# A change to a kernel

A Trainium2 kernel in raw Bass for eight cores. Each change is traced through the code before it is run; then its result is given, and at the end why.

## The inputs

From the reference program:

~~~python
kernel_name = 'mk_seq_preln_d1_jaxref_1024_325dd4'
def setup_inputs(seed: int = 0):
    np.random.seed(seed)
    _w = jnp.asarray
    def _L0_attn_setup():
        import jax, jax.numpy as jnp
        import numpy as np
        DIM = 1024
        HEADS = 16
        GROUPS = 4
        DIM_HEAD = 64
        INNER = HEADS * DIM_HEAD
        KV_DIM = 2 * DIM_HEAD * GROUPS
        B, N = (4, 2048)
        EPS = 1e-06
        def _layernorm(x, scale, bias, eps=EPS):
            mu = jnp.mean(x, axis=-1, keepdims=True)
            var = jnp.mean(jnp.square(x - mu), axis=-1, keepdims=True)
            return (x - mu) * jax.lax.rsqrt(var + eps) * scale + bias
        key = jax.random.key(seed)
        ks = jax.random.split(key, 10)
        lecun = lambda k, shape: jax.random.normal(k, shape, jnp.float32) * (1.0 / np.sqrt(shape[0]))
        return {'x': jax.random.normal(ks[0], (B, N, DIM), jnp.float32), 'ln_scale': jnp.ones((DIM,), jnp.float32), 'ln_bias': jnp.zeros((DIM,), jnp.float32), 'Wq': lecun(ks[1], (DIM, INNER)), 'Wkv': lecun(ks[2], (DIM, KV_DIM)), 'qn_scale': jnp.ones((DIM_HEAD,), jnp.float32), 'qn_bias': jnp.zeros((DIM_HEAD,), jnp.float32), 'kn_scale': jnp.ones((DIM_HEAD,), jnp.float32), 'kn_bias': jnp.zeros((DIM_HEAD,), jnp.float32), 'Wout': lecun(ks[3], (INNER, DIM))}
    _L0_attn_in = _L0_attn_setup()
    def _L0_ffn_setup():
        import jax, jax.numpy as jnp
        import numpy as np
        EMBED_DIM = 1024
        HIDDEN = 4 * EMBED_DIM
        BATCH, SEQ = (4, 4096)
        EPS = 1e-05
        def _quant_weight(w):
            s = jnp.clip(jnp.mean(jnp.abs(w)), EPS, None)
            wq = jnp.clip(jnp.round(w / s), -1.0, 1.0) * s
            return w + jax.lax.stop_gradient(wq - w)
        def _quant_act(x):
            scale = 127.0 / jnp.clip(jnp.max(jnp.abs(x), axis=-1, keepdims=True), EPS, None)
            xq = jnp.clip(jnp.round(x * scale), -128.0, 127.0) / scale
            return x + jax.lax.stop_gradient(xq - x)
        def _bitlinear(x, w):
            return jnp.einsum('bsi,oi->bso', _quant_act(x), _quant_weight(w))
        key = jax.random.key(seed)
        k1, k2, k3 = jax.random.split(key, 3)
        x = jax.random.normal(k1, (BATCH, SEQ, EMBED_DIM), dtype=jnp.float32)
        w1 = jax.random.normal(k2, (HIDDEN, EMBED_DIM), dtype=jnp.float32) * (1.0 / np.sqrt(EMBED_DIM))
        w2 = jax.random.normal(k3, (EMBED_DIM, HIDDEN), dtype=jnp.float32) * (1.0 / np.sqrt(HIDDEN))
        return {'x': x, 'w1': w1, 'w2': w2}
    _L0_ffn_in = _L0_ffn_setup()
    _d = {
        "L0_attn_x": _L0_attn_in["x"],
        "L0_attn_ln_scale": _L0_attn_in["ln_scale"],
        "L0_attn_ln_bias": _L0_attn_in["ln_bias"],
        "L0_attn_Wq": _L0_attn_in["Wq"],
        "L0_attn_Wkv": _L0_attn_in["Wkv"],
        "L0_attn_qn_scale": _L0_attn_in["qn_scale"],
        "L0_attn_qn_bias": _L0_attn_in["qn_bias"],
        "L0_attn_kn_scale": _L0_attn_in["kn_scale"],
        "L0_attn_kn_bias": _L0_attn_in["kn_bias"],
        "L0_attn_Wout": _L0_attn_in["Wout"],
        "L0_ffn_w1": _L0_ffn_in["w1"],
        "L0_ffn_w2": _L0_ffn_in["w2"],
    }
    _x0 = _d["L0_attn_x"]
    _d["L0_attn_x"] = jax.random.normal(jax.random.fold_in(jax.random.key(seed), 1), (16, 2048, 1024), dtype=_x0.dtype)
    del _x0
    return _d
~~~

## The kernel

This version passes the check below. Parts that the changes do not touch are left out, as marked.

~~~python
import numpy as np
import ml_dtypes
from contextlib import ExitStack
import concourse.bass as bass
import concourse.mybir as mybir
from concourse.bass_utils import run_bass_kernel_spmd
from concourse.alu_op_type import AluOpType as OP
F32 = mybir.dt.float32
BF16 = mybir.dt.bfloat16
F16 = mybir.dt.float16
F8 = mybir.dt.float8e4
AF = mybir.ActivationFunctionType
AX = mybir.AxisListType
NSEQ, N, D, NH, NG, DH, HID = 2, 2048, 1024, 16, 4, 64, 4096
NT = NSEQ * N // 128
NB = NSEQ * N // 512
RND = 1536.0
TABLES = "natural_log_exp_and_others"
SLOTS = {"SG": 6, "SH": 4, "LK": 8, "LX": 4, "LAO": 2, "OUT": 4, "SPL": 4}
DMA = ("CONST", "SG", "SH", "LK", "LX", "LAO", "AOS", "OUT", "SPL", "LXT", "WRO", "WRQ", "WQS", "WOS")
TILES = {1: (0, 2), 2: (2, 6), 3: (6, 10), 4: (10, 14), 5: (14, 18), 6: (18, 22), 7: (22, 26), 8: (26, 32)}
STAGE = {2: 3, 3: 7, 4: 11, 5: 15, 6: 19}
FIRST = 36
PE_JOBS = ("XT", "KV", "KT", "Q", "QT", "AT", "WO", "YT", "F1", "HT", "F2", "WS")
def by_act(m, r):
    return r % 2 == 1 and (m == 1 or r < 10)
def chunk(j):
    return 10 + j if j < 6 else j - 6
class Plan:
    def __init__(self):
        self.order = {e: [] for e in ("pe", "act", "dve", "pool", "sp")}
        self.count = {}
        self.value = {}
        self.bank = {}
        self.due = []
        self.now = 0
    def put(self, engine, kind, *ix):
        name = kind + (str(ix[-1] % SLOTS[kind]) if kind in SLOTS else "")
        self.count[name] = self.count.get(name, 0) + 1
        self.value[(kind, *ix)] = (name, self.count[name] * (16 if kind in DMA else 1))
        self.order[engine].append((kind, *ix))
        if kind in PE_JOBS:
            self.bank[(kind, *ix)] = len(self.bank)
    def at(self, delay, engine, kind, *ix):
        self.due.append((self.now + delay, engine, kind, *ix))
    def flush(self, until=None):
        left = []
        for k, (when, *job) in enumerate(self.due):
            if until is not None and tuple(until) in self.value:
                left = left + self.due[k:]
                break
            if when <= self.now or until is not None:
                self.put(*job)
            else:
                left.append((when, *job))
        self.due = left
    def need(self, *job):
        if job not in self.value:
            self.flush(until=job)
        assert job in self.value, job
def make_plan():
    pl = Plan()
    put, at = pl.put, pl.at
    def lk(b):
        for T in range(4 * b, 4 * b + 4):
            put("sp", "LK", T)
    def bn(b):
        for T in range(4 * b, 4 * b + 4):
            put("dve", "BN", T)
    def x_in(b):
        lk(b)
        bn(b)
    def tick():
        pl.now += 1
        pl.flush()
    def x_norm(b):
        put("act", "RX", b)
        if b < 4:
            put("dve", "NM", b)
        for T in range(4 * b, 4 * b + 4):
            put("act" if b < 4 else "dve", "XN", T)
    def xt(b, j):
        put("pe", "XT", b, j)
        put("act" if b < 4 else "dve", "XTE", b, j)
    def kv(T):
        put("pe", "KV", T)
        put("act", "KVE", T)
        put("pool", "KSQ", T)
        if T % 4:
            put("dve", "KRD", T - 1)
    def k_hat(b):
        if b > 0:
            put("sp", "SPL", b)
        put("dve", "KRD", 4 * b + 3)
        put("act", "RK", b)
        for T in range(4 * b, 4 * b + 4):
            put("pool", "KN", T)
    def kt(b):
        put("pe", "KT", b)
        put("dve", "KTE", b)
    def q(T, h):
        if T >= 2:
            pl.need("QN", T - 2)
        put("pe", "Q", T, h)
        put("dve", "QE", T, h)
        if h == 1:
            put("pool", "QSQ", T)
            at(2, "dve", "QRD", T)
            at(3, "act", "RQ", T)
            at(4, "dve", "QN", T)
    def qt(T):
        pl.need("QN", T)
        put("pe", "QT", T)
        put("dve", "QTE", T)
    def lao(T):
        put("sp", "LAO", T)
    def at_(T):
        put("pe", "AT", T)
        put("dve", "ATE", T)
    def wo(T, h):
        pl.need("LX", T)
        if T and h == 0:
            pl.need("YQ", T - 1)
        put("pe", "WO", T, h)
        put("dve", "WOE", T, h)
        if h == 1:
            put("dve", "BN3", T)
            at(2, "act", "R3", T)
            at(3, "dve", "YQ", T)
    def yt(T):
        pl.need("YQ", T)
        put("pe", "YT", T)
        put("dve", "YTE", T)
    def f1(T, n):
        if T and n == 0:
            pl.need("HQ", T - 1)
        put("pe", "F1", T, n)
        put("dve", "F1E", T, n)
        if n == 7:
            at(1, "act", "GEL", T)
            at(2, "dve", "HQ", T)
    def ht(T, j):
        pl.need("HQ", T)
        put("pe", "HT", T, j)
        put("dve", "HTE", T, j)
    def f2(T, h, k):
        if k == 0:
            put("pe", "F2", T, h)
        else:
            pl.order["pe"].append(("F2+", T, h, k))
        if k == 3:
            put("dve", "F2E", T, h)
            if h == 1:
                put("sp", "OUT", T)
                if T + 4 < NT:
                    at(1, "sp", "LX", T + 4)
    def F1(T):
        return [(2.0, f1, T, n) for n in range(8)]
    def F2(T):
        return [(2.0, f2, T, h, k) for h in (0, 1) for k in range(4)]
    def HT(T):
        return [(0.6, ht, T, j) for j in range(4)]
    def Q(T):
        return [(2.0, q, T, h) for h in (0, 1)]
    def WO(T):
        return [(2.0, wo, T, h) for h in (0, 1)]
    def sg_user(i):
        if i < 2:
            return ("dve", "WKC", i)
        if i < 6:
            return ("pool", "WQC", i - 2)
        if i < 10:
            return ("act", "WOC", i - 6)
        if i < 42:
            m, r = 1 - (i - 10) // 16, (i - 10) % 16
            return ("act", "WA", m, r) if by_act(m, r) else ("dve", "WD", m, r)
        return ("dve", "WT", 0, i - 42)
    def weights(i):
        if i < 58:
            job = sg_user(i)
            if job[1] == "WQC":
                put("dve", "WQM", job[2])
            put(*job)
            if job[1] == "WQC" and job[2] == 3:
                put("sp", "WQS", 0)
            if job[1] == "WOC" and job[2] == 3:
                put("sp", "WOS", 0)
            if i in (25, 41):
                put("pe", "WS", job[2])
                put("dve", "WSE", job[2])
        else:
            put("dve", "WT", 1, i - 58)
        if 6 <= i < 37 or 43 <= i < 53:
            put("sp", "SG", i + 5)
        if 55 <= i < 71:
            put("sp", "SH", i - 55)
    put("pool", "ONES", 0)
    x_in(0)
    put("sp", "CONST", 0)
    x_norm(0)
    put("dve", "BND", 0)
    put("act", "BNA", 0)
# ... lines 203 to 221 left out
    for T in range(4):
# ... lines 223 to 232 left out
    for j in range(4):
        xt(2, j)
    weights(3)
    x_norm(3)
    k_hat(1)
    weights(4)
    weights(5)
    kv(8)
    kv(9)
    kt(1)
    kv(10)
    kv(11)
    put("sp", "SG", 8)
    put("sp", "SG", 9)
    put("sp", "SG", 10)
    xt(3, 0)
    q(0, 0)
    xt(3, 1)
    q(0, 1)
    tick()
    xt(3, 2)
    q(1, 0)
    tick()
    xt(3, 3)
    k_hat(2)
    tick()
    q(1, 1)
    tick()
    kv(12)
    qt(0)
    kv(13)
    tick()
    kt(2)
    q(2, 0)
    kv(14)
    tick()
    q(2, 1)
    kv(15)
    tick()
    qt(1)
    k_hat(3)
    tick()
    q(3, 0)
    tick()
    q(3, 1)
    tick()
    qt(2)
    kt(3)
    lk(4)
    tick()
    tick()
    tick()
    qt(3)
    bn(4)
    stream = 6
    for p in range(NB + 1):
        jobs = []
        if p == 0:
            for b in range(4, 8):
                jobs += [(0.0, x_norm, b)]
                if b < 7:
                    jobs += [(0.0, x_in, b + 1)]
                jobs += [(0.6, xt, b, 0), (0.6, xt, b, 1)]
                if b > 4:
                    jobs += [(0.0, k_hat, b - 1)]
                jobs += [(0.6, xt, b, 2), (0.6, xt, b, 3)]
                if b > 4:
                    jobs += [(0.6, kt, b - 1)]
                jobs += [(2.0, kv, T) for T in range(4 * b, 4 * b + 4)]
            jobs += [(0.0, k_hat, 7)]
        A = 4 * (p + 1)
        if p < 2:
            jobs += [(0.0, put, "sp", "LXT", p + 1)]
            jobs += Q(A) + [(0.6, kt, 7)] * (p == 0) + Q(A + 1) + [(0.6, qt, A)] + Q(A + 2) + [(0.6, qt, A + 1)] + Q(A + 3)
            jobs += [(0.6, qt, A + 2), (0.6, qt, A + 3)]
            if p == 1:
                jobs += [(0.0, put, "sp", "WRO", 1), (0.0, lao, 0), (0.0, lao, 1)]
                jobs += [(0.0, put, "sp", "LX", t) for t in range(4)]
                jobs += [(0.0, None)]
        if p:
            for T in range(*TILES[p]):
                if T == 0:
                    jobs += [(0.6, at_, 0)] + WO(0)
                jobs += [(0.6, yt, T)]
                if T + 1 < NT:
                    jobs += [(0.6, at_, T + 1)] + WO(T + 1)
                stage = STAGE.get(p) == T
                if stage:
                    jobs += [(0.0, put, "sp", "WRQ", p), (0.0, put, "sp", "LXT", p + 1)]
                jobs += F1(T)
                if stage:
                    jobs += HT(T - 1) + Q(A) + Q(A + 1) + Q(A + 2) + [(0.6, qt, A)] + Q(A + 3)
                    jobs += [(0.0, put, "sp", "WRO", p), (0.6, qt, A + 1), (0.6, qt, A + 2)] + F2(T - 1)[:4] + [(0.6, qt, A + 3)]
                    jobs += [(0.0, lao, T + 2)] + F2(T - 1)[4:]
                else:
                    if T + 2 < NT:
                        jobs += [(0.0, lao, T + 2)]
                    if T:
                        jobs += HT(T - 1) + F2(T - 1)
            if p == NB:
                jobs += HT(NT - 1) + F2(NT - 1)
        total = sum(j[0] for j in jobs)
        pos, spent, granted = 0, 0.0, 0.0
        bonus = 5.0
        base = (total - (TILES[p][1] - TILES[p][0]) * bonus if 0 < p < NB else total) / 64
        hold = [k for k, j in enumerate(jobs) if j[1] is None]
        if hold:
            early = sum(j[0] for j in jobs[:hold[0]])
            base, then = early / (FIRST - 4), (total - early - bonus) / (64 - FIRST)
        for k in range(64):
            pl.now += 1
            gelu = any(d[2] == "GEL" and d[0] <= pl.now for d in pl.due)
            pl.flush()
            if hold and k == FIRST:
                jobs.pop(hold[0])
                base, granted = then, spent
            while stream < min(74, 6 + (68 * (64 * p + k)) // (64 + FIRST)):
                weights(stream)
                stream += 1
            granted += base + (bonus if gelu and 0 < p < NB else 0.0)
            mid = spent if 1 < p < NB and k == 0 else (spent + granted) / 2
            last = k == 63
            if p < NB:
                i = 128 * p + 2 * k
                for kt2 in (i, i + 1):
                    put("pe", "S", kt2)
                    put("act", "EXP", kt2)
            while pos < len(jobs) and jobs[pos][1] and spent + jobs[pos][0] / 2 < mid:
                cost, fn, *args = jobs[pos]
                fn(*args)
                spent += cost
                pos += 1
            if p < NB or (p == NB and k == 0):
                for kt2 in (128 * p + 2 * k - 2, 128 * p + 2 * k - 1):
                    if kt2 >= 0:
# ... lines 368 to 370 left out
                        if kt2 % 128 == 127:
                            put("sp", "AOS", kt2 // 128)
            while pos < len(jobs) and jobs[pos][1] and (last or spent + jobs[pos][0] / 2 < granted):
                cost, fn, *args = jobs[pos]
                fn(*args)
                spent += cost
                pos += 1
        assert pos == len(jobs)
# ... lines 379 to 382 left out
    def __init__(self, q, plan, sems):
        self.q, self.plan, self.sems, self.passed = q, plan, sems, {}
    def wait_ge(self, *job):
        name, value = self.plan.value[job]
        if self.passed.get(name, 0) < value:
            self.q.wait_ge(self.sems[name], value)
            self.passed[name] = value
def build_program(detect_races=True):
# ... lines 391 to 394 left out
    x_in = nc.dram_tensor("x", [NSEQ * N, D], F32, kind="ExternalInput").ap()
    wq_in = nc.dram_tensor("wq", [D, D], F32, kind="ExternalInput").ap()
    wkv_in = nc.dram_tensor("wkv", [D, 512], F32, kind="ExternalInput").ap()
    wout_in = nc.dram_tensor("wout", [D, D], F32, kind="ExternalInput").ap()
    w1t_in = nc.dram_tensor("w1t", [D, HID], F32, kind="ExternalInput").ap()
    w2t_in = nc.dram_tensor("w2t", [HID, D], F32, kind="ExternalInput").ap()
    ln2_in = nc.dram_tensor("ln2", [128, 16], F32, kind="ExternalInput").ap()
    qkn_in = nc.dram_tensor("qkn", [128, 4], F32, kind="ExternalInput").ap()
    qkr_in = nc.dram_tensor("qkr", [128, 256], F32, kind="ExternalInput").ap()
    idb_in = nc.dram_tensor("idb", [128, 128], BF16, kind="ExternalInput").ap()
    idh_in = nc.dram_tensor("idh", [128, 128], F16, kind="ExternalInput").ap()
    ones_in = nc.dram_tensor("ones", [128, 128], F32, kind="ExternalInput").ap()
    y_out = nc.dram_tensor("y", [NSEQ * N, D], F32, kind="ExternalOutput").ap()
    scr_x = nc.dram_tensor("scr_x", [NB, 128, 4096], BF16).ap()
    scr_ao = nc.dram_tensor("scr_ao", [NB, 128, 4096], BF16).ap()
    scr_wq = nc.dram_tensor("scr_wq", [128, 8192], BF16).ap()
    scr_wo = nc.dram_tensor("scr_wo", [128, 8192], BF16).ap()
    def sb(name, width, dt):
        return es.enter_context(nc.sbuf_tensor(name, [128, width], dt))[:]
    W1f = sb("W1", 8 * HID, F8)
    W1 = W1f.rearrange("p (c w) -> p c w", w=HID)
    WOB = W1f.bitcast(BF16)[:, 8192:16384]
    W2f = sb("W2", 32 * D, F8)
    W2 = W2f.rearrange("p (c w) -> p c w", w=D)
    WR = sb("WR", 8192, BF16)
    WRc = WR.rearrange("p (c w) -> p c w", w=D)
    K = sb("K", 2 * 2 * N, BF16).rearrange("p (s g n) -> p s g n", s=2, g=2)
    V = sb("V", 2 * 4 * 16 * 65, BF16).rearrange("p (s g k d) -> p s g k d", s=2, g=4, k=16)
    QB = [sb(f"QB{i}", 4096, BF16) for i in range(2)]
    QBc = [a.rearrange("p (c w) -> p c w", w=512) for a in QB]
    WKV = QBc[1]
    Pf = sb("P", 4 * 1024, BF16)
    P = Pf.rearrange("p (k w) -> p k w", w=1024)
    AOf = sb("AO", 4 * 1024, BF16)
    AO = AOf.rearrange("p (t w) -> p t w", w=1024)
    XS = sb("XS", 2 * 1024, F32).rearrange("p (k w) -> p k w", w=1024)
    XSb = XS.rearrange("p k w -> p (k w)").bitcast(BF16)
    AOL = XSb[:, 0:2048].rearrange("p (k w) -> p k w", w=1024)
    AOT = XSb[:, 2048:4096].rearrange("p (k c w) -> p k c w", k=2, c=8)
    XQ = sb("XQ", 1024, F32)
    X2 = sb("X2", 4 * 1024, F32).rearrange("p (k w) -> p k w", w=1024)
    XC = sb("XC", 1024, F32)
    YB = sb("YB", 1024, F32)
    YQ = YB.bitcast(F16)[:, 0:1024]
    YT = YB.bitcast(BF16)[:, 1024:2048].rearrange("p (c w) -> p c w", w=128)
    KR = YB.rearrange("p (k w) -> p k w", w=256)
    KS = XC.rearrange("p (k w) -> p k w", w=256)
    H = sb("H", HID, F32)
    HQ = sb("HQ", HID, F16)
    XN = HQ.bitcast(BF16).rearrange("p (t w) -> p t w", w=1024)
    HT = sb("HT", HID, BF16)
    HTc = HT.rearrange("p (c w) -> p c w", w=128)
    XT = [a.rearrange("p (c w) -> p c w", w=512) for a in (QB[0], HT, Pf, HT, XSb, HT, XSb, HT)]
    SG = [W2f.bitcast(F32)[:, 2048 * k:2048 * k + 2048] for k in range(4)] + \
        [H[:, 2048 * k:2048 * k + 2048] for k in range(2)]
    SH = [SG[4], SG[5], HQ.bitcast(F32), HT.bitcast(F32)]
    XK = [X2[:, k] for k in range(4)] + [W1f.bitcast(F32)[:, 1024 * k:1024 * k + 1024] for k in range(4)]
    QH = sb("QH", 2 * 1024, BF16).rearrange("p (k w) -> p k w", w=1024)
    KH = XC.bitcast(BF16)[:, 1024:2048].rearrange("p (t w) -> p t w", w=256)
# ... lines 454 to 460 left out
    def col(name, width):
        cols[name] = sb("s_" + name, width, F32)
        return cols[name]
# ... lines 464 to 469 left out
    mvx = col("mvx", 2 * NT)
    rx = col("rx", NT)
    nmx = col("nmx", 16)
# ... lines 473 to 487 left out
    PS = es.enter_context(nc.psum_tensor("PS", [128, 2 * 1024], F32))[:].rearrange("p (k w) -> p k w", w=1024)
    PV = es.enter_context(nc.psum_tensor("PV", [128, 1024], F32))[:]
    PA = es.enter_context(nc.psum_tensor("PA", [128, 1024], F32))[:]
    PVr = PV.rearrange("p (r w) -> p r w", w=512)
    def bank(dt, *job):
        k = pl.bank[job] % 2
        return PA[:, 512 * k:512 * k + 512] if dt == F32 else \
            PA.bitcast(dt)[:, 1024 * k:1024 * k + 1024]
    CONSUMER = {"XT": "XTE", "KV": "KVE", "KT": "KTE", "Q": "QE", "QT": "QTE", "AT": "ATE", "WO": "WOE",
                "YT": "YTE", "F1": "F1E", "HT": "HTE", "F2": "F2E", "WS": "WSE"}
    by_bank = {n: job for job, n in pl.bank.items()}
    sems = {name: es.enter_context(nc.semaphore("m_" + name)) for name in pl.count}
    vseq = es.enter_context(nc.semaphore("vseq"))
    aseq = es.enter_context(nc.semaphore("aseq"))
    blk = es.enter_context(nc.Block())
    def stages(T):
        return max([2] + [p + 1 for p in STAGE if STAGE[p] + 2 <= T])
    @blk.sync
    def _(q):
        sp = Queue(q, pl, sems)
        for kind, *ix in pl.order["sp"]:
# ... lines 509 to 512 left out
            elif kind == "SG":
# ... lines 514 to 521 left out
                elif 16 <= i < 42:
                    m, r = 1 - (i - 16) // 16, (i - 16) % 16
                    sp.wait_ge("WA" if by_act(m, r) else "WD", m, r)
                elif i >= 48:
                    sp.wait_ge("WT", 0, i - 48)
# ... lines 527 to 540 left out
            elif kind == "SH":
# ... lines 542 to 547 left out
                    sp.wait_ge("XT", 7, 3)
                else:
                    sp.wait_ge("SPL", 7)
                    sp.wait_ge("KV", 31)
                q.dma_start(out=SH[r % 4].rearrange("p (c w) -> p c w", w=1024),
                            in_=w2t_in[256 * r:256 * r + 256].rearrange("(c p) w -> p c w", p=128)
                            ).then_inc(sems[f"SH{r % 4}"], 16)
            elif kind == "LK":
                T, = ix
                if T >= 8:
                    sp.wait_ge("XN", T // 4 * 4 - 5)
                q.dma_start(out=XK[T % 8], in_=x_in[128 * T:128 * T + 128]).then_inc(sems[f"LK{T % 8}"], 16)
            elif kind == "LX":
                T, = ix
                if T >= 4:
                    sp.wait_ge("OUT", T - 4)
                else:
                    sp.wait_ge("XN", 31)
                q.dma_start(out=X2[:, T % 4], in_=x_in[128 * T:128 * T + 128]).then_inc(sems[f"LX{T % 4}"], 16)
            elif kind == "AOS":
                p, = ix
                sp.wait_ge("NRM", 8 * p + 7)
                q.dma_start(out=scr_ao[p], in_=AOf).then_inc(sems["AOS"], 16)
            elif kind == "LAO":
                T, = ix
# ... lines 573 to 576 left out
                q.dma_start(out=AOL[:, T % 2], in_=scr_ao[T // 4, :, 1024 * (T % 4):1024 * (T % 4) + 1024]
                            ).then_inc(sems[f"LAO{T % 2}"], 16)
            elif kind == "SPL":
                b, = ix
                sp.wait_ge("XTE", b, 3)
                q.dma_start(out=scr_x[b], in_=(None, HT, Pf, HT, XSb, HT, XSb, HT)[b]).then_inc(sems[f"SPL{b % 4}"], 16)
            elif kind == "LXT":
                b, = ix
                sp.wait_ge("SPL", b)
                if b == 1:
                    sp.wait_ge("KV", 31)
# ... lines 588 to 602 left out
            elif kind == "WRQ":
                p, = ix
                sp.wait_ge("WO", STAGE[p] + 1, 1)
                q.dma_start(out=WR, in_=scr_wq).then_inc(sems["WRQ"], 16)
            elif kind == "OUT":
                T, = ix
                sp.wait_ge("F2E", T, 1)
                q.dma_start(out=y_out[128 * T:128 * T + 128], in_=X2[:, T % 4]).then_inc(sems[f"OUT{T % 4}"], 16)
        for T in range(NT - 4, NT):
            sp.wait_ge("OUT", T)
    @blk.tensor
    def _(q):
        pe = Queue(q, pl, sems)
        def free(kind, *ix):
            n = pl.bank[(kind, *ix)]
            if n >= 2:
                was, *wix = by_bank[n - 2]
                pe.wait_ge(CONSUMER[was], *wix)
        q.wait_ge(sems["CONST"], 96)
        for kind, *ix in pl.order["pe"]:
# ... lines 623 to 653 left out
            elif kind == "XT":
                b, j = ix
                free("XT", b, j)
                pe.wait_ge("XN", 4 * b + 3)
                o = bank(BF16, "XT", b, j)
                for c in (0, 1):
# ... lines 660 to 663 left out
            elif kind == "KV":
                T, = ix
# ... lines 666 to 702 left out
            elif kind == "QT":
                T, = ix
# ... lines 705 to 711 left out
            elif kind == "AT":
                T, = ix
# ... lines 714 to 720 left out
            elif kind == "WO":
# ... lines 722 to 726 left out
                for c in range(8):
                    ins = q.matmul(out=o, lhsT=AOT[:, T % 2, c], rhs=WRc[:, c, 512 * h:512 * h + 512],
                                   start=(c == 0), stop=(c == 7))
                ins.then_inc(sems["WO"], 1)
            elif kind == "YT":
                T, = ix
# ... lines 733 to 739 left out
            elif kind == "F1":
# ... lines 741 to 748 left out
                ins.then_inc(sems["F1"], 1)
            elif kind == "HT":
                T, j = ix
                free("HT", T, j)
                pe.wait_ge("HQ", T)
                o = bank(F16, "HT", T, j)
                for c in range(8):
                    ins = q.transpose(out=o[:, 128 * c:128 * c + 128],
                                      in_=HQ[:, 1024 * j + 128 * c:1024 * j + 128 * c + 128], identity=idh)
                ins.then_inc(sems["HT"], 1)
            elif kind in ("F2", "F2+"):
                T, h, k = (*ix, 0) if kind == "F2" else ix
                if k == 0:
                    free("F2", T, h)
                    pe.wait_ge("HTE", T, 3)
                    pe.wait_ge("WT", 1, 15)
                o = bank(F32, "F2", T, h)
                for c in range(8 * k, 8 * k + 8):
                    ins = q.matmul(out=o, lhsT=HTc[:, c], rhs=W2[:, c, 512 * h:512 * h + 512],
                                   start=(c == 0), stop=(c == 31))
                if k == 3:
                    ins.then_inc(sems["F2"], 1)
            elif kind == "WS":
                m, = ix
                free("WS", m)
                pe.wait_ge("WA", m, 15 if m else 9)
                pe.wait_ge("WD", m, 14 if m else 15)
                o = bank(F32, "WS", m)
                q.matmul(out=o[:, 0:16], lhsT=ones, rhs=wsum[:, 16 * m:16 * m + 16],
                         start=True, stop=True).then_inc(sems["WS"], 1)
    @blk.scalar
    def _(q):
        act = Queue(q, pl, sems)
        seq = [0]
        def then(ins):
            ins.then_inc(aseq, 1)
            seq[0] += 1
            q.wait_ge(aseq, seq[0])
        q.preload_act_table_set(TABLES)
        act.wait_ge("ONES", 0)
        for kind, *ix in pl.order["act"]:
            if kind == "EXP":
# ... lines 791 to 794 left out
                act.wait_ge("BNE", 0)
                act.wait_ge("SPL", 2)
                act.wait_ge("KV", 11)
                q.activation(out=P[:, i % 4], in_=PS[:, i % 2], func=AF.Exp, bias=nbnd[:, 0:1],
                             scale=0.125).then_inc(sems["EXP"], 1)
            elif kind == "GEL":
                T, = ix
                q.preload_act_table_set("gelu_and_others")
                act.wait_ge("F1E", T, 7)
                q.activation(out=H, in_=H, func=AF.Gelu).then_inc(sems["GEL"], 1)
                q.preload_act_table_set(TABLES)
            elif kind == "BNA":
                act.wait_ge("BND", 0)
                q.preload_act_table_set("sqrt_and_others")
                q.activation(out=gsum[:, 6:8], in_=gsum[:, 1:3], func=AF.Sqrt).then_inc(sems["BNA"], 1)
                q.preload_act_table_set(TABLES)
            elif kind == "RX":
                b, = ix
                act.wait_ge("BN", 4 * b + 3)
                v = mvx[:, 8 * b:8 * b + 8].rearrange("p (t k) -> p t k", k=2)[:, :, 1]
                o = rx[:, 4 * b:4 * b + 4]
                then(q.activation(out=o, in_=v, func=AF.Ln, bias=cst[:, 0:1], scale=float(1.0 + 1e-6)))
                q.activation(out=o, in_=o, func=AF.Exp, scale=-0.5).then_inc(sems["RX"], 1)
            elif kind == "XN":
                T, = ix
                b, t = divmod(T, 4)
                act.wait_ge("NM", b)
                if b:
                    act.wait_ge("XT", b - 1, 3)
                q.activation(out=XN[:, t], in_=XK[T % 8], func=AF.Identity, bias=nmx[:, T:T + 1],
                             scale=rx[:, T:T + 1]).then_inc(sems["XN"], 1)
            elif kind == "XTE":
                b, j = ix
                act.wait_ge("XT", b, j)
                if j == 0 and b == 3:
                    act.wait_ge("SPL", 1)
                    act.wait_ge("KV", 7)
                o = bank(BF16, "XT", b, j)
                xn = XT[b]
                for k in (0, 1):
                    c = 2 * j + k
                    ins = q.activation(out=xn[:, c], in_=o[:, 512 * k:512 * k + 512], func=AF.Identity,
                                       bias=ln2[:, 8 + c:9 + c], scale=ln2[:, c:c + 1])
                ins.then_inc(sems["XTE"], 1)
            elif kind == "KVE":
                T, = ix
# ... lines 841 to 846 left out
                q.activation(out=V[:, s, :, kt, 0:64], in_=o[:, 256:512].rearrange("p (g d) -> p g d", d=64),
                             func=AF.Copy)
                q.activation(out=KR[:, T % 4], in_=o[:, 0:256], func=AF.Copy).then_inc(sems["KVE"], 1)
            elif kind == "RK":
                b, = ix
                act.wait_ge("KRD", 4 * b + 3)
                o = rk[:, 16 * (b % 2):16 * (b % 2) + 16]
                then(q.activation(out=o, in_=ssk[:, 16 * (b % 2):16 * (b % 2) + 16], func=AF.Ln,
                                  bias=cst[:, 1:2], scale=1.0 / 64))
                q.activation(out=o, in_=o, func=AF.Exp, scale=-0.5).then_inc(sems["RK"], 1)
            elif kind == "RQ":
                T, = ix
                act.wait_ge("QRD", T)
                o = rq[:, 16 * (T % 2):16 * (T % 2) + 16]
                then(q.activation(out=o, in_=ssq[:, 16 * (T % 2):16 * (T % 2) + 16], func=AF.Ln,
                                  bias=cst[:, 1:2], scale=1.0 / 64))
                q.activation(out=o, in_=o, func=AF.Exp, scale=-0.5).then_inc(sems["RQ"], 1)
            elif kind == "R3":
                T, = ix
                act.wait_ge("BN3", T)
                o = r3[:, T:T + 1]
                then(q.activation(out=o, in_=mv3[:, 2 * T + 1:2 * T + 2], func=AF.Ln, bias=cst[:, 2:3]))
                q.activation(out=o, in_=o, func=AF.Exp, scale=-0.5).then_inc(sems["R3"], 1)
            elif kind == "WOC":
                i, = ix
                act.wait_ge("SG", 6 + i)
                q.activation(out=WOB[:, 2048 * i:2048 * i + 2048], in_=SG[i],
                             func=AF.Copy).then_inc(sems["WOC"], 1)
            elif kind == "WA":
                m, r = ix
# ... lines 877 to 879 left out
                q.activation(out=w, in_=w, func=AF.Abs,
                             accum_out=wsum[:, 16 * m + r:16 * m + r + 1]).then_inc(sems["WA"], 1)
    @blk.gpsimd
    def _(q):
        pool = Queue(q, pl, sems)
        for kind, *ix in pl.order["pool"]:
# ... lines 886 to 897 left out
            elif kind == "KSQ":
                T, = ix
                pool.wait_ge("KVE", T)
                if T >= 2:
                    pool.wait_ge("KRD", T - 2)
                q.tensor_tensor(out=KS[:, T % 2], in0=KR[:, T % 4], in1=KR[:, T % 4],
                                op=OP.mult).then_inc(sems["KSQ"], 1)
            elif kind == "KN":
                T, = ix
# ... lines 907 to 916 left out
            elif kind == "QSQ":
                T, = ix
# ... lines 919 to 924 left out
    def _(q):
        dve = Queue(q, pl, sems)
        seq = [0]
        def then(ins):
            ins.then_inc(vseq, 1)
            seq[0] += 1
            q.wait_ge(vseq, seq[0])
        for kind, *ix in pl.order["dve"]:
# ... lines 933 to 967 left out
                                            op0=OP.mult, op1=OP.add))
                q.tensor_scalar(out=nbnd, in0=gsum[:, 0:1], scalar1=-0.125 * 1.02, scalar2=-0.5,
                                op0=OP.mult, op1=OP.add).then_inc(sems["BNE"], 1)
            elif kind == "BN":
                T, = ix
                dve.wait_ge("LK", T)
                if T >= 2:
                    dve.wait_ge("BN", T - 2)
                st = bst[:, T % 2]
                q.bn_stats(out=st[:, 0:6], in_=XK[T % 8][:, 0:512])
                then(q.bn_stats(out=st[:, 6:12], in_=XK[T % 8][:, 512:1024]))
                q.bn_aggr(out=mvx[:, 2 * T:2 * T + 2], in_=st).then_inc(sems["BN"], 1)
            elif kind == "NM":
                b, = ix
                dve.wait_ge("RX", b)
                m = mvx[:, 8 * b:8 * b + 8].rearrange("p (t k) -> p t k", k=2)[:, :, 0]
                q.scalar_tensor_tensor(out=nmx[:, 4 * b:4 * b + 4], in0=m, scalar=-1.0, in1=rx[:, 4 * b:4 * b + 4],
                                       op0=OP.mult, op1=OP.mult).then_inc(sems["NM"], 1)
            elif kind == "XN":
                T, = ix
                b, t = divmod(T, 4)
                dve.wait_ge("RX", b)
                dve.wait_ge("BN", T)
                if b:
                    dve.wait_ge("XT", b - 1, 3)
                q.tensor_scalar(out=XN[:, t], in0=XK[T % 8], scalar1=mvx[:, 2 * T:2 * T + 1],
                                scalar2=rx[:, T:T + 1], op0=OP.subtract, op1=OP.mult).then_inc(sems["XN"], 1)
            elif kind == "XTE":
                b, j = ix
                dve.wait_ge("XT", b, j)
                if j == 0 and b == 4:
                    dve.wait_ge("QN", 3)
                elif j == 0:
                    dve.wait_ge("SPL", b - 2)
                    dve.wait_ge("KV", 4 * b - 5)
                o = bank(BF16, "XT", b, j)
                xn = XT[b]
                for k in (0, 1):
                    c = 2 * j + k
                    ins = q.tensor_scalar(out=xn[:, c], in0=o[:, 512 * k:512 * k + 512], scalar1=ln2[:, c:c + 1],
                                          scalar2=ln2[:, 8 + c:9 + c], op0=OP.mult, op1=OP.add)
                ins.then_inc(sems["XTE"], 1)
            elif kind == "KRD":
                T, = ix
                dve.wait_ge("KSQ", T)
                k = T // 4 % 2 * 16 + T % 4 * 4
                q.tensor_reduce(out=ssk[:, k:k + 4], in_=KS[:, T % 2].rearrange("p (g d) -> p g d", d=64),
                                axis=AX.X, op=OP.add).then_inc(sems["KRD"], 1)
            elif kind == "KTE":
                b, = ix
# ... lines 1018 to 1023 left out
            elif kind == "QE":
# ... lines 1025 to 1028 left out
                if T >= 4:
                    dve.wait_ge("SPL", 6)
                    dve.wait_ge("KV", 27)
                if T >= 12:
                    dve.wait_ge("WO", STAGE[T // 4 - 1] + 1, 1)
                q.tensor_copy(out=XS[:, T % 2, 512 * h:512 * h + 512],
                              in_=bank(F32, "Q", T, h)).then_inc(sems["QE"], 1)
            elif kind == "QRD":
                T, = ix
# ... lines 1038 to 1041 left out
            elif kind == "QN":
                T, = ix
# ... lines 1044 to 1050 left out
            elif kind == "QTE":
                T, = ix
# ... lines 1053 to 1060 left out
            elif kind == "ATE":
                T, = ix
                dve.wait_ge("AT", T)
                dve.wait_ge("QN", 4 * stages(T) + 3)
                if T >= 2:
                    dve.wait_ge("WO", T - 2, 1)
                q.tensor_copy(out=AOT[:, T % 2], in_=bank(BF16, "AT", T).rearrange("p (c w) -> p c w", w=128)
                              ).then_inc(sems["ATE"], 1)
            elif kind == "WOE":
                T, h = ix
                dve.wait_ge("WO", T, h)
                dve.wait_ge("LX", T)
                q.tensor_tensor(out=X2[:, T % 4, 512 * h:512 * h + 512], in0=bank(F32, "WO", T, h),
                                in1=X2[:, T % 4, 512 * h:512 * h + 512], op=OP.add).then_inc(sems["WOE"], 1)
            elif kind == "BN3":
                T, = ix
# ... lines 1077 to 1086 left out
            elif kind == "YQ":
                T, = ix
# ... lines 1089 to 1103 left out
            elif kind == "YTE":
                T, = ix
# ... lines 1106 to 1119 left out
            elif kind == "HQ":
                T, = ix
                dve.wait_ge("GEL", T)
                dve.wait_ge("WSE", 1)
                if T >= 1:
                    dve.wait_ge("HQ", T - 1)
                    dve.wait_ge("HT", T - 1, 3)
                else:
                    dve.wait_ge("XT", 7, 3)
# ... lines 1129 to 1136 left out
            elif kind == "HTE":
                T, j = ix
                dve.wait_ge("HT", T, j)
                if T >= 1:
                    dve.wait_ge("F2", T - 1, 1)
                else:
                    dve.wait_ge("SPL", 7)
                q.tensor_scalar(out=HT[:, 1024 * j:1024 * j + 1024], in0=bank(F16, "HT", T, j), scalar1=-RND,
                                scalar2=None, op0=OP.add).then_inc(sems["HTE"], 1)
            elif kind == "F2E":
                T, h = ix
                dve.wait_ge("F2", T, h)
                dve.wait_ge("HQ", T)
                q.scalar_tensor_tensor(out=X2[:, T % 4, 512 * h:512 * h + 512], in0=bank(F32, "F2", T, h),
# ... lines 1151 to 1176 left out
            elif kind == "WSE":
# ... lines 1178 to 1185 left out
                q.tensor_scalar(out=r[:, 4:5], in0=r[:, 1:2], scalar1=-0.5, scalar2=None,
                                op0=OP.mult).then_inc(sems["WSE"], 1)
            elif kind == "WD":
                m, r = ix
                dve.wait_ge("SG", 26 - 16 * m + r)
                dve.wait_ge("ONES", 0)
                q.tensor_reduce(out=wsum[:, 16 * m + r:16 * m + r + 1], in_=SG[(26 - 16 * m + r) % 6], axis=AX.X,
                                op=OP.add, apply_absolute_value=True).then_inc(sems["WD"], 1)
            elif kind == "WT":
                m, r = ix
                dve.wait_ge("WSE", m)
                if m == 0:
                    if r >= 6:
                        dve.wait_ge("SG", 42 + r)
                    dve.wait_ge("WOS", 0)
                    dve.wait_ge("XN", 31)
                    src = SG[r % 6]
                    r = chunk(r)
                else:
                    dve.wait_ge("SH", r)
                    dve.wait_ge("WT", 0, 15)
                    src = SH[r % 4]
                dst = W1[:, r // 2, 2048 * (r % 2):2048 * (r % 2) + 2048] if m == 0 else \
                    W2f[:, 2048 * r:2048 * r + 2048]
                then(q.tensor_scalar(out=dst, in0=src, scalar1=wred[:, 16 * m + 4:16 * m + 5], scalar2=None,
# ... lines 1211 to 1213 left out
    es.close()
    return nc
def head_order():
    out = []
    for c in range(8):
        a = c if c < 4 else c + 4
        out += list(range(64 * a, 64 * a + 64)) + list(range(64 * a + 256, 64 * a + 320))
    return np.array(out)
def make_inmaps(L):
    x = np.ascontiguousarray(np.asarray(L["L0_attn_x"], dtype=np.float32))
# ... lines 1224 to 1226 left out
    shared = dict(
# ... lines 1228 to 1235 left out
        qkn=np.ascontiguousarray(np.stack([np.tile(a, 2) for a in norms], axis=1)),
        qkr=np.ascontiguousarray(np.tile(np.concatenate(norms)[None], (128, 1))),
# ... lines 1238 to 1247 left out
def kernel(**inputs):
    nc = build_program()
    maps = make_inmaps(inputs)
    res = run_bass_kernel_spmd(nc, maps, core_ids=list(range(8)))
    out = np.empty((16, N, D), dtype=np.float32)
    for core in range(8):
        out[2 * core:2 * core + 2] = res.results[core]["y"].reshape(NSEQ, N, D)
    return out
~~~

## The check

Each version is built for the chip and then run in the instruction-level simulator with its race detector on. The run must end, and the outputs must be finite and agree with the reference within bounds. A version can fail by a data race, a semaphore race, a deadlock, NaN or inf, wrong values, a read of memory that it has not written, or a refusal by the build. The simulator fills memory that was never written with NaN and refuses most reads of bytes that still belong to an earlier tile. The race detector takes semaphore waits and drains, with what follows from them, as order. Queue order serves between TensorE's matmuls and transposes, except in the row-tile case below; on another engine it does not order a compute instruction's write after an earlier compute instruction's read, whatever the distance. It also counts as data races, when nothing orders them, two engines on one PSUM bank and 32-partition quadrant, reads included; two matmuls from different row tiles of one tiling mode into one bank and quadrant; and two Pool instructions in which different Q7 cores both read or both write the same 16 partitions, the cores being counted from each operand's start partition. A wait on an engine's compute instruction covers its earlier compute instructions. Most reads of SBUF or PSUM bytes last written under another tensor's name are refused, padding included.

## Change 1, to the kernel above

~~~diff
--- before.py
+++ after.py
@@ -18,12 +18,12 @@
 TABLES = "natural_log_exp_and_others"
 SLOTS = {"SG": 6, "SH": 4, "LK": 8, "LX": 4, "LAO": 2, "OUT": 4, "SPL": 4}
 DMA = ("CONST", "SG", "SH", "LK", "LX", "LAO", "AOS", "OUT", "SPL", "LXT", "WRO", "WRQ", "WQS", "WOS")
-TILES = {1: (0, 2), 2: (2, 6), 3: (6, 10), 4: (10, 14), 5: (14, 18), 6: (18, 22), 7: (22, 26), 8: (26, 32)}
-STAGE = {2: 3, 3: 7, 4: 11, 5: 15, 6: 19}
-FIRST = 36
+TILES = {1: (0, 3), 2: (3, 7), 3: (7, 11), 4: (11, 15), 5: (15, 19), 6: (19, 23), 7: (23, 27), 8: (27, 32)}
+STAGE = {2: 4, 3: 8, 4: 12, 5: 16, 6: 20}
+FIRST = 24
 PE_JOBS = ("XT", "KV", "KT", "Q", "QT", "AT", "WO", "YT", "F1", "HT", "F2", "WS")
 def by_act(m, r):
-    return r % 2 == 1 and (m == 1 or r < 10)
+    return r % 4 != 3 if m else r % 2 == 1 and r < 10
 def chunk(j):
     return 10 + j if j < 6 else j - 6
 class Plan:
@@ -77,6 +77,8 @@
         put("act", "RX", b)
         if b < 4:
             put("dve", "NM", b)
+        xn(b)
+    def xn(b):
         for T in range(4 * b, 4 * b + 4):
             put("act" if b < 4 else "dve", "XN", T)
     def xt(b, j):
@@ -92,6 +94,10 @@
         if b > 0:
             put("sp", "SPL", b)
         put("dve", "KRD", 4 * b + 3)
+        k_hat2(b)
+    def gap(cost):
+        return (cost, list)
+    def k_hat2(b):
         put("act", "RK", b)
         for T in range(4 * b, 4 * b + 4):
             put("pool", "KN", T)
@@ -175,6 +181,8 @@
             m, r = 1 - (i - 10) // 16, (i - 10) % 16
             return ("act", "WA", m, r) if by_act(m, r) else ("dve", "WD", m, r)
         return ("dve", "WT", 0, i - 42)
+    def pace(step):
+        return 20 + step if step < 22 else 42 + (step - 22) // 2
     def weights(i):
         if i < 58:
             job = sg_user(i)
@@ -254,52 +262,71 @@
     q(1, 0)
     tick()
     xt(3, 3)
+    weights(6)
+    weights(7)
     k_hat(2)
     tick()
     q(1, 1)
     tick()
     kv(12)
     qt(0)
+    weights(8)
     kv(13)
     tick()
     kt(2)
     q(2, 0)
+    weights(9)
     kv(14)
     tick()
     q(2, 1)
     kv(15)
     tick()
+    weights(10)
+    weights(11)
     qt(1)
     k_hat(3)
     tick()
     q(3, 0)
+    weights(12)
+    weights(13)
     tick()
     q(3, 1)
+    weights(14)
     tick()
     qt(2)
     kt(3)
     lk(4)
+    weights(15)
+    weights(16)
     tick()
+    weights(17)
     tick()
+    weights(18)
     tick()
     qt(3)
     bn(4)
-    stream = 6
+    weights(19)
+    stream = 20
     for p in range(NB + 1):
         jobs = []
         if p == 0:
             for b in range(4, 8):
-                jobs += [(0.0, x_norm, b)]
+                jobs += [(0.0, put, "act", "RX", b)] + [gap(1.5)] + [(0.0, xn, b)]
+                if b > 4:
+                    jobs += [(0.0, put, "dve", "KRD", 4 * b - 1), (0.0, put, "sp", "SPL", b - 1)]
                 if b < 7:
-                    jobs += [(0.0, x_in, b + 1)]
-                jobs += [(0.6, xt, b, 0), (0.6, xt, b, 1)]
+                    jobs += [(0.0, lk, b + 1)]
+                jobs += [gap(2.0), (0.6, xt, b, 0), (0.6, xt, b, 1)]
                 if b > 4:
-                    jobs += [(0.0, k_hat, b - 1)]
+                    jobs += [(0.0, k_hat2, b - 1)]
                 jobs += [(0.6, xt, b, 2), (0.6, xt, b, 3)]
+                if b < 7:
+                    jobs += [(0.0, bn, b + 1)]
+                jobs += [(2.0, kv, 4 * b), (2.0, kv, 4 * b + 1)]
                 if b > 4:
                     jobs += [(0.6, kt, b - 1)]
-                jobs += [(2.0, kv, T) for T in range(4 * b, 4 * b + 4)]
-            jobs += [(0.0, k_hat, 7)]
+                jobs += [(2.0, kv, 4 * b + 2), (2.0, kv, 4 * b + 3)]
+            jobs += [gap(2.0), (0.0, put, "dve", "KRD", 31), (0.0, put, "sp", "SPL", 7), gap(2.0), (0.0, k_hat2, 7)]
         A = 4 * (p + 1)
         if p < 2:
             jobs += [(0.0, put, "sp", "LXT", p + 1)]
@@ -311,24 +338,30 @@
                 jobs += [(0.0, None)]
         if p:
             for T in range(*TILES[p]):
+                new = p > 1 and T == TILES[p][0]
                 if T == 0:
                     jobs += [(0.6, at_, 0)] + WO(0)
+                if new:
+                    jobs += [(0.0, lao, T + 1)]
                 jobs += [(0.6, yt, T)]
-                if T + 1 < NT:
-                    jobs += [(0.6, at_, T + 1)] + WO(T + 1)
+                out = [(0.6, at_, T + 1)] + WO(T + 1) if T + 1 < NT else []
+                if not new:
+                    jobs += out
                 stage = STAGE.get(p) == T
                 if stage:
                     jobs += [(0.0, put, "sp", "WRQ", p), (0.0, put, "sp", "LXT", p + 1)]
                 jobs += F1(T)
+                if new:
+                    jobs += HT(T - 1) + out
                 if stage:
                     jobs += HT(T - 1) + Q(A) + Q(A + 1) + Q(A + 2) + [(0.6, qt, A)] + Q(A + 3)
                     jobs += [(0.0, put, "sp", "WRO", p), (0.6, qt, A + 1), (0.6, qt, A + 2)] + F2(T - 1)[:4] + [(0.6, qt, A + 3)]
                     jobs += [(0.0, lao, T + 2)] + F2(T - 1)[4:]
                 else:
-                    if T + 2 < NT:
+                    if T + 2 < NT and T + 2 < 4 * p:
                         jobs += [(0.0, lao, T + 2)]
                     if T:
-                        jobs += HT(T - 1) + F2(T - 1)
+                        jobs += F2(T - 1) if new else HT(T - 1) + F2(T - 1)
             if p == NB:
                 jobs += HT(NT - 1) + F2(NT - 1)
         total = sum(j[0] for j in jobs)
@@ -346,11 +379,11 @@
             if hold and k == FIRST:
                 jobs.pop(hold[0])
                 base, granted = then, spent
-            while stream < min(74, 6 + (68 * (64 * p + k)) // (64 + FIRST)):
+            while stream < min(74, pace(64 * p + k)):
                 weights(stream)
                 stream += 1
             granted += base + (bonus if gelu and 0 < p < NB else 0.0)
-            mid = spent if 1 < p < NB and k == 0 else (spent + granted) / 2
+            mid = spent if 1 < p and k == 0 else (spent + granted) / 2
             last = k == 63
             if p < NB:
                 i = 128 * p + 2 * k
@@ -554,9 +587,11 @@
                             ).then_inc(sems[f"SH{r % 4}"], 16)
             elif kind == "LK":
                 T, = ix
-                if T >= 8:
+                if T >= 16:
+                    sp.wait_ge("XN", T // 4 * 4 - 1 if T >= 20 else 11)
+                elif T >= 8:
                     sp.wait_ge("XN", T // 4 * 4 - 5)
-                q.dma_start(out=XK[T % 8], in_=x_in[128 * T:128 * T + 128]).then_inc(sems[f"LK{T % 8}"], 16)
+                q.dma_start(out=XK[T % (8 if T < 16 else 4)], in_=x_in[128 * T:128 * T + 128]).then_inc(sems[f"LK{T % 8}"], 16)
             elif kind == "LX":
                 T, = ix
                 if T >= 4:
@@ -771,8 +806,8 @@
             elif kind == "WS":
                 m, = ix
                 free("WS", m)
-                pe.wait_ge("WA", m, 15 if m else 9)
-                pe.wait_ge("WD", m, 14 if m else 15)
+                pe.wait_ge("WA", m, 14 if m else 9)
+                pe.wait_ge("WD", m, 15)
                 o = bank(F32, "WS", m)
                 q.matmul(out=o[:, 0:16], lhsT=ones, rhs=wsum[:, 16 * m:16 * m + 16],
                          start=True, stop=True).then_inc(sems["WS"], 1)
@@ -821,7 +856,7 @@
                 act.wait_ge("NM", b)
                 if b:
                     act.wait_ge("XT", b - 1, 3)
-                q.activation(out=XN[:, t], in_=XK[T % 8], func=AF.Identity, bias=nmx[:, T:T + 1],
+                q.activation(out=XN[:, t], in_=XK[T % (8 if T < 16 else 4)], func=AF.Identity, bias=nmx[:, T:T + 1],
                              scale=rx[:, T:T + 1]).then_inc(sems["XN"], 1)
             elif kind == "XTE":
                 b, j = ix
@@ -974,8 +1009,8 @@
                 if T >= 2:
                     dve.wait_ge("BN", T - 2)
                 st = bst[:, T % 2]
-                q.bn_stats(out=st[:, 0:6], in_=XK[T % 8][:, 0:512])
-                then(q.bn_stats(out=st[:, 6:12], in_=XK[T % 8][:, 512:1024]))
+                q.bn_stats(out=st[:, 0:6], in_=XK[T % (8 if T < 16 else 4)][:, 0:512])
+                then(q.bn_stats(out=st[:, 6:12], in_=XK[T % (8 if T < 16 else 4)][:, 512:1024]))
                 q.bn_aggr(out=mvx[:, 2 * T:2 * T + 2], in_=st).then_inc(sems["BN"], 1)
             elif kind == "NM":
                 b, = ix
@@ -990,7 +1025,7 @@
                 dve.wait_ge("BN", T)
                 if b:
                     dve.wait_ge("XT", b - 1, 3)
-                q.tensor_scalar(out=XN[:, t], in0=XK[T % 8], scalar1=mvx[:, 2 * T:2 * T + 1],
+                q.tensor_scalar(out=XN[:, t], in0=XK[T % (8 if T < 16 else 4)], scalar1=mvx[:, 2 * T:2 * T + 1],
                                 scalar2=rx[:, T:T + 1], op0=OP.subtract, op1=OP.mult).then_inc(sems["XN"], 1)
             elif kind == "XTE":
                 b, j = ix
@@ -1198,7 +1233,7 @@
                     if r >= 6:
                         dve.wait_ge("SG", 42 + r)
                     dve.wait_ge("WOS", 0)
-                    dve.wait_ge("XN", 31)
+                    dve.wait_ge("XN", 15)
                     src = SG[r % 6]
                     r = chunk(r)
                 else:
~~~

### Trace

1. Hunks in order.
 - Constants: `TILES`, `STAGE` and `FIRST` shift, and `by_act` gives m=1 twelve WA and four WD.
 - `x_norm` splits off `xn`, `k_hat` splits off `k_hat2`, and `gap` and `pace` are new.
 - Prologue: `weights(6)` to `weights(19)` move in. The p=0 list is re-ordered and `stream` starts at 20.
 - Tile loop: `new` tiles load `lao(T+1)` late and place AT and WO after HT. The LAO put of the non-stage branch gains `T + 2 < 4 * p`.
 - `mid = spent` now also covers p=8.
 - LK, XN and BN use `XK[T%4]` from T=16, with new LK waits.
 - WS waits change, and WT m=0 waits for XN 15 instead of XN 31.

2. Helpers. `gap(2.0)` is `(2.0, list)`. The loop calls `fn(*args)`, which is `list()`: legal, truthy, and it emits nothing. `assert pos == len(jobs)` still holds, because k=63 runs everything left.

3. XK slots. Does LK 16 overwrite live data? It writes X2 slot 0, last used by tile 8, and waits for XN 11. XN 11 on ACT follows NM 2, RX 2 and BN 11, so the BN reads are covered too. LK 20 waits for `20-1`, XN 19. That is on DVE after BN 19 and covers both readers of slots 0..3. LK 28 waits for XN 27. The semaphore `LK{T%8}` keeps its name: LK 20 adds to LK4 after LK 12, which BN 12 had waited for. LX 0..3 wait for XN 31. Ordered.

4. WT m=0 after XN 15. XK[4..7] are bytes 0..16383 of W1 and tiles 12..15 are their last users. XN 15 (ACT) implies NM 3, hence BN 15. Chunks 10..15 lie at bytes 20480..32767 inside WOB, where `dve.wait_ge("WOS", 0)` holds them. Can the shared XN semaphore reach 16 early through DVE's XN 16? DVE waits for `("XT", 3, 3)`, and PE waited there for XN 15. No.

5. Abs sums. m=1: r=14 gives 14%4=2, so WA, and r=15 gives 3, so WD. `wait_ge("WA", m, 14 if m else 9)` and `("WD", m, 15)` name the last job of each list. For m=0, r=9 is the last WA and r=15 the last WD. The in-place `AF.Abs` destroys signs, but m=0 r≥10 stays on DVE with no write, and WT m=0 r=0..5 reuses exactly those (chunk 10..15). W2 is reloaded through SH. The few left-out lines of WA are not seen.

6. SG in the prologue. `weights(6)` puts WOC 0 and SG 11; SG 8..10 were put before. SG i+5 reuses the slot of user i-1, already put. SG 16 (at weights(11)) waits for WA 1,0 from weights(10). SG 19 waits for WD 1,3 from weights(13). WOS 0 at weights(9) follows WOC 3, whose source SG 9 is earlier on SP. WOC writes bytes 16384 up, beside XK's 0..16383. No wait points to a later put.

7. SH against SPL 7. SH 3 waits for SPL 7 on the same SP queue; does the faster pace put it first? The p=0 costs: b=4 is 1.5+2+2.4+8=13.9; b=5..7 are 14.5 each, 57.4 together. The tail is 4.0, and Q/QT/KT 19.0, total 80.4, base 1.25625 a step. SPL 7 stands at spent 59.4, reached when (k+1)*1.25625 > 59.4, so k=47. SH 3 is at i=58, needing `42+(s-22)//2` ≥ 59, so s=56. SPL 7 and KV 31 come first, by nine steps. SH 2 (i=57, s=54) waits for XT 7,3, also earlier. No deadlock.

8. End of stream. i=73 needs pace 74, so s=86, which is p=1 k=22. The hold opens at k=24, so WT 1,15 is put before F1 of tile 0. H, W1 and W2 users keep their order relative to the stream.

9. Re-ordered K work at b=5. RX 5 waits for BN 23, put during b=4. KRD 19 comes before XTE 5. SPL 4 waits for XTE 4,3, put earlier. XTE 5,0 waits for SPL 3 and KV 15. RK 4 and KN 16..19 stand before KV 20, so the KR slots are consumed by earlier-put jobs. KT 4 after KV 20 and 21 needs KN 19, ahead of KSQ 20 on Pool. KS uses XC bytes 0..2047 and KH 2048..4095, so KSQ 20 does not touch KT's input. KRD and SPL counts keep ascending order.

10. LAO. p=1: LAO 0,1, then 2 (2<4) and 3; at T=2, 4<4 fails. p=2: T=3 is `new` and puts LAO 4, then LAO 5; the stage at T=4 puts LAO 6; T=5 puts 7; T=6 stops. p=3 starts with LAO 8. p=7 ends with 27, and p=8 puts 28 and later tiles up to 31. Does LAO 4 precede AOS 1 on SP? At k=0 `mid = spent`, so `spent < mid` is false and nothing runs before the AOS put. For LAO 28, `1 < p` now includes p=8, whose k=0 puts AOS 7. Each tile is loaded once.

11. XS aliasing at the stage. AOL and AOT are the two halves of XS, which QE overwrites. p=2: AT 5 and WO 5 come before Q(12), and QE 12 waits for `("WO", STAGE[2]+1, 1)` = WO 5,1. LAO 6 is put after QT 15. `stages(6)` is 3, so ATE 6 waits for QN 15; `stages(5)` stays 2. WRQ waits for WO 5,1, already put. The LAO and WRO waits are partly left out, but STAGE drives the printed ones consistently.

12. New tile order: YT 3, F1 3, HT 2, AT 4, WO 4, F2 2. HQ 3 waits for HT 2,3 and is due two ticks after F1 3,7; is HT 2 put before it? The gelu bonus of 5.0 arrives one tick after, against HT's cost of 2.4, so yes. WO 4 needs LX 4, put one tick after OUT 0 in p=1. YQ 4 follows YT 3. F2's accumulation meets no other bank job between its k parts, so PA rotation holds. HT(T-1) appears once per tile.

13. One remainder: YQ 4 now usually lands after HQ 3 on DVE, with F2E 2 later. The bodies of YQ and HQ are partly left out, so scratch shared between them is not visible. HQ followed by a later YQ already occurred every tile.

14. Weighing. The riskiest new access is the WT write into W1 during tiles 16..31. It is closed by `XK[T % (8 if T < 16 else 4)]` together with the XN 15 wait. The tightest queue order, SH 3 against SPL 7, closes by arithmetic. No fault is found in printed lines, and the remaining doubt is the left-out scratch waits. The forecast is a pass.

Verdict before the run: it passes the check (chance of passing: 84 in 100).

### Result

The version passed the check. It also gave the right result on a Trainium2 chip.

## Why change 1 passed

A near version deadlocked:

~~~text
DeadlockException: Deadlock detected!
simulate(): machine quiescent with 5 timeline(s) still parked — deadlock:
  Core 0: DVE waits for PE, PE waits for DVE.
  Core 0: DVE is stuck at I-27476 (EventSemaphore, just before kernel.py:1165): m_HT (Sem186) is 105 and must be >= 108. PE I-19218 (Matmult, kernel.py:791) would add 1, but comes 8 instructions after I-19210, where PE is stuck; 22 more instructions would add to it.
  Core 0: PE is stuck at I-19210 (EventSemaphore, just before kernel.py:791): m_WOE (Sem176) is 57 and must be >= 58. DVE I-27488 (TensorTensor, kernel.py:1108) would add 1, but comes 12 instructions after I-27476, where DVE is stuck; 6 more instructions would add to it.
[cut]
~~~

From that version to this one:

~~~diff
--- before.py
+++ after.py
@@ -353,5 +353,5 @@
                 jobs += F1(T)
                 if new:
-                    jobs += out
+                    jobs += HT(T - 1) + out
                 if stage:
                     jobs += HT(T - 1) + Q(A) + Q(A + 1) + Q(A + 2) + [(0.6, qt, A)] + Q(A + 3)
@@ -362,5 +362,5 @@
                         jobs += [(0.0, lao, T + 2)]
                     if T:
-                        jobs += HT(T - 1) + F2(T - 1)
+                        jobs += F2(T - 1) if new else HT(T - 1) + F2(T - 1)
             if p == NB:
                 jobs += HT(NT - 1) + F2(NT - 1)
~~~

The easiest place to break is the first tile of a pass, where AT and WO moved behind F1. `at(2, "dve", "HQ", T)` places HQ T on DVE two ticks after `F1 T,7`, and HQ T waits for `("HT", T - 1, 3)`. DVE runs its queue in order, so no consumer that PE needs in order to reach that HT may stand behind HQ T.

The near version had `jobs += out` there and put HT later. Its message shows the cycle. m_HT must reach 108 = 4·27, so HQ 27 waits for HT 26,3. m_HT is 105, so HT 26,0 is done. PE needs m_WOE 58 = 2·29, that is WOE 28,1, probably through `free` for HT 26,1. WOE 28,1 stands 12 instructions behind the stuck HQ 27.

That is p=8, where `bonus if gelu and 0 < p < NB` gives nothing. Recounted, the pass costs 211.8, about 3.31 per step. With at most 1.0 of overshoot, at least 2.31 is left at the next tick. AT and WO first need 3.6 before WO 28,1 is placed. `HT(T - 1) + out` needs only 2.1 for the fourth HT, so all four stand before HQ 27, and `F2(T - 1) if new` avoids a second HT. The rule comes from the code's queue order; the message confirms the cycle.

The trace in hindsight. The forecast was right. Step 12 met the deciding order, HT before HQ, but tested it only for tile 3 and rested on the gelu bonus of 5.0. That bonus is absent at p=8, where the near version hung on tile 27; the base of about 3.31 per step carries it there. Step 14 named the W1 write and SH 3 against SPL 7 as the riskiest places and left this one out. The counts of step 7 (80.4, 1.25625, k=47, s=56) recompute, as do those of step 8. Steps 5, 11 and 13 leaned partly on left-out lines; the pass settles step 13's doubt about shared YQ and HQ scratch for the check.

To carry over. When jobs are re-ordered around a consumer that is placed by a delay, check on every pass, above all the last where pacing terms switch off, that the producers it waits for are placed before it and need nothing behind it on its own queue.
